# A change to a kernel

A Trainium2 kernel in raw Bass. Each change is traced through the code before it is run; then its result is given, and at the end why.

## The inputs

From the reference program:

~~~python
kernel_name = 'mk_vit_tower_cls_d1_tok_img1024_r4_911b40'
~~~

The reference program's inputs, by name, type and shape:

~~~text
x: float32 [32, 3, 256, 256]
cls_tok: float32 [1, 1, 256]
L0_tok_scharr: float32 [2, 1, 3, 3]
L0_attn_W1: float32 [256, 1024]
L0_attn_b1: float32 [1024]
L0_attn_W2: float32 [256, 256]
L0_attn_b2: float32 [256]
L0_attn_gamma: float32 [256]
L0_attn_beta: float32 [256]
L0_ffn_r1_w: float32 [128, 262]
L0_ffn_r1_b: float32 [128]
L0_ffn_r2_w: float32 [32, 128]
L0_ffn_w_up: float32 [32, 1024, 256]
L0_ffn_w_down: float32 [32, 256, 512]
L0_ffn_a_up: float32 [16, 256, 256]
L0_ffn_a_down: float32 [16, 256, 128]
~~~

## The kernel

This version passes the check below. Parts that the changes do not touch are left out, as marked.

~~~python
from contextlib import ExitStack
import numpy as np
import concourse.bass as bass
from concourse import mybir
P = 128
C3 = 3
D = 256
R = 256
S = R + 1
H = 16
DH = D // H
NE = 32
# ... lines 13 to 15 left out
AINTER = 128
NG = 16
SLOTS = 384
ROW = 260
LN_EPS = 1e-5
GRAY = (0.2989, 0.587, 0.114)
# ... lines 22 to 36 left out
CEM = CFI + 3
CIO = CEM + 96
CTN = CIO + 128
# ... lines 40 to 42 left out
NC_ = CRS + 1
def constants(nb):
# ... lines 45 to 75 left out
    c[:, CIO:CIO + 128] = np.arange(128)
# ... lines 77 to 80 left out
    for st in range(3):
        c[:, CFI + st] = nb * S + st * P + p
    return c
def build(nc, x, cls_rows, w1, b1uv, b1qk, w2, b2, gb, taps, r1w, r1s, r1b, r2w, wexp, consts, out,
          NB=32, CAP=321):
    f32, f32r, bf16, i32 = mybir.dt.float32, mybir.dt.float32r, mybir.dt.bfloat16, mybir.dt.int32
# ... lines 87 to 92 left out
    with ctx:
        names = set()
        def sb(name, shape, dt=f32):
            return ctx.enter_context(nc.sbuf_tensor(name, shape, dt))
        def sem(name):
            assert name not in names
            names.add(name)
            return ctx.enter_context(nc.semaphore(name))
# ... lines 101 to 105 left out
        cst = sb("cst", [P, NC_])
        ident = cst[:, CI:CI + 128]
# ... lines 108 to 111 left out
        slot_token = sb("slot_token", [P, 3 * NE], i32)
        pre_cls = sb("pre_cls", [P, P])
        ph1 = ExitStack()
        def s1(name, shape, dt=f32):
            return ph1.enter_context(nc.sbuf_tensor(name, shape, dt))
# ... lines 117 to 142 left out
        ps_av = [ctx.enter_context(nc.psum_tensor(f"ps_av{i}", [P, 512], f32)) for i in range(2)]
        ps_f = [ctx.enter_context(nc.psum_tensor(f"ps_f{i}", [P, 512], f32)) for i in range(2)]
        def wait(eng, s, value):
            if isinstance(value, int) and value <= 0:
                return
            eng.wait_ge(s, value)
        def mm3(o, lhs, rhs, first, last):
            lh, ll = lhs
            rh, rl = rhs
            nc.tensor.matmul(o, lh, rh, start=first, stop=False)
# ... lines 153 to 173 left out
        loaded, r1s_loaded, filled = sem("loaded"), sem("r1s_loaded"), sem("filled")
        su_dve, su_act, su_pool, su_pe = sem("su_dve"), sem("su_act"), sem("su_pool"), sem("su_pe")
        with nc.Block() as block:
            loads = [
                (cst[:, :], consts), (w1f, w1.rearrange("(k p) n -> p k n", p=P)), (w2f, w2.rearrange("(k p) n -> p k n", p=P)),
# ... lines 179 to 209 left out
            def _(dve):
# ... lines 211 to 219 left out
                nc.vector.tensor_copy(fill[:, :, ROW - 1].bitcast(i32), cst[:, CFI:CFI + 3])
# ... lines 221 to 223 left out
                link(nc.vector.tensor_scalar(clsn, clsf, mv["z"][:, 0, 0:1], rs["z"][:, 0:1], ALU.subtract, ALU.mult))
# ... lines 225 to 230 left out
                nc.vector.tensor_tensor(w1s[:, 1, :, :], w1f, w1s[:, 0, :, :].bitcast(f32), ALU.subtract)
                nc.vector.tensor_tensor(w2s[:, 1, :, :], w2g, w2s[:, 0, :, :].bitcast(f32), ALU.subtract)
                nc.vector.tensor_tensor(r1ws[:, 1, :, :], r1f, r1ws[:, 0, :, :].bitcast(f32), ALU.subtract)
                for dy in range(3):
                    for dx in range(3):
                        for o in range(2):
                            dst = bandf[0:96, dx, 64 * o:64 * o + 64]
                            shift = cst[0:96, CSH + 64 * dy:CSH + 64 * dy + 64]
# ... lines 239 to 245 left out
                nc.vector.tensor_tensor(band[:, 1, :, :], bandf[0:96], band[:, 0, :, :].bitcast(f32), ALU.subtract)
# ... lines 247 to 250 left out
                link(nc.vector.tensor_tensor(bias2[:, :], ps_av[0][:, 0:256], b2f, ALU.add))
                dve.wait_ge(su_act, 1)
                for m, src in enumerate((2, 0)):
                    for a in range(2):
                        last = nc.vector.tensor_scalar(kqf[:, m, a, :], cst[:, CMK + 128 * a:CMK + 128 * a + 128],
                                                       qkcf[:, src + a, 0:1], None, ALU.mult)
                dve.wait_ge(su_pool, 2)
                link(nc.vector.tensor_tensor(
                    vcf[0:96, :].rearrange("p (tl a x) -> p tl a x", tl=8, a=2)[:, :, :, 0:16],
                    cst[0:96, CMV:CMV + 512].rearrange("p (tl a x) -> p tl a x", tl=8, a=2)[:, :, :, 0:16],
# ... lines 261 to 264 left out
                nc.vector.tensor_tensor(kc[:, 1, :, :], kqf[:, 0, :, :], kc[:, 0, :, :].bitcast(f32), ALU.subtract)
                nc.vector.tensor_tensor(qc[:, 1, :, :], kqf[:, 1, :, :], qc[:, 0, :, :].bitcast(f32), ALU.subtract)
                vrow = vc[32:64, :, :].rearrange("p t c -> p (t c)")
                nc.vector.tensor_tensor(vrow, vcf[32:64, :], vrow.bitcast(f32), ALU.subtract)
                dve.wait_ge(r1s_loaded, 16)
                nc.vector.tensor_scalar(r1st[:, :], r1st[:, :], cst[0:96, CRS:CRS + 1], None, ALU.mult)
# ... lines 271 to 275 left out
            def _(pe):
# ... lines 277 to 288 left out
                for kt in range(2):
                    last = nc.tensor.matmul(ps_av[0][:, 0:256], betaf[:, kt, :], w2f[:, kt, :], start=kt == 0, stop=kt == 1)
                last.then_inc(su_pe, 1)
                pe.wait_ge(su_dve, 14)
                for a in range(2):
                    last = nc.tensor.matmul(ps_av[1][0:32, 0:16], qkcf[:, a, :], kqf[:, 0, a, 0:16], start=a == 0, stop=a == 1)
                last.then_inc(su_pe, 1)
            @block.scalar
            def _(act):
# ... lines 298 to 304 left out
                nc.scalar.activation(sccf[0:32, :], ps_av[1][0:32, 0:16], ACT.Silu).then_inc(su_act, 1)
# ... lines 306 to 337 left out
        x_loaded, gray_a, gray_sum, gray_hi, gray_split = (sem(n) for n in ("x_loaded", "gray_a", "gray_sum", "gray_hi", "gray_split"))
        halo_loaded, conv_done, abs_done, h0_done, h0b_done = (sem(n) for n in ("halo_loaded", "conv_done", "abs_done", "h0_done", "h0b_done"))
        stat_a, ve_a, rs_a, xn_done, xt_ps, xt_hi, xt_done = (sem(n) for n in ("stat_a", "ve_a", "rs_a", "xn_done", "xt_ps", "xt_hi", "xt_done"))
        qk_ps, qk_act, qk_hi, qk_lo, stacked, uv_ps, uv_sum, uv_act = (sem(n) for n in ("qk_ps", "qk_act", "qk_hi", "qk_lo", "stacked", "uv_ps", "uv_sum", "uv_act"))
        cls_ps, cls_act, cls_hi, cls_ready, scores, attn, av_ps, av_out = (sem(n) for n in ("cls_ps", "cls_act", "cls_hi", "cls_ready", "scores", "attn", "av_ps", "av_out"))
        va_done, va_sum, crow_done, crow_out, avt_ps, y_done = (sem(n) for n in ("va_done", "va_sum", "crow_done", "crow_out", "avt_ps", "y_done"))
        stat_z, ve_z, rs_z, z_done, zt_ps, zt_hi, zt_done, w2_ps, h2_done, h2_out = (sem(n) for n in ("stat_z", "ve_z", "rs_z", "z_done", "zt_ps", "zt_hi", "zt_done", "w2_ps", "h2_done", "h2_out"))
        stat_h, ve_h, rs_h, xf_done, xf_out, axf_done = (sem(n) for n in ("stat_h", "ve_h", "rs_h", "xf_done", "xf_out", "axf_done"))
        stat_x, mean_sq, var_sq, sq_root, st_done, xft_ps, xft_hi, xft_done, stt_done, r1_ps, pre_done = (sem(n) for n in ("stat_x", "mean_sq", "var_sq", "sq_root", "st_done", "xft_ps", "xft_hi", "xft_done", "stt_done", "r1_ps", "pre_done"))
        pre_out = sem("pre_out")
        bna, bnz, bnh, bnx = (sem(n) for n in ("bna", "bnz", "bnh", "bnx"))
        def has(m):
            return not isinstance(m, int) or 0 <= m < NB
# ... lines 351 to 363 left out
        def st_count(m):
            return av_count(m + 2, 1) if not isinstance(m, int) or m < NB - 2 else 4 * NB + m - (NB - 2) + 1
        UNITS = ["E", "A0", "D0", "D1", "B0", "B1", "B2", "D2", "A1", "B3", "D3", "G0", "B4", "D4"]
        LAG = {"E": 0, "G": -2, "D": -1, "B": 1, "A": 2}
        READ = {"E": (cls_act, 1, 1), "G0": (pre_done, 1, 1), "D0": (y_done, 2, 1), "D1": (y_done, 2, 2),
                "B0": (xt_done, 1, 1), "A0": (abs_done, 2, 1), "A1": (abs_done, 2, 2),
                "B1": (qk_act, 2, 1), "B2": (qk_act, 2, 2), "B3": (uv_sum, 2, 1), "B4": (uv_sum, 2, 2),
                "D2": (zt_done, 1, 1), "D3": (h2_done, 1, 1), "D4": (xft_done, 1, 1)}
# ... lines 372 to 388 left out
        def _(pe):
# ... lines 390 to 400 left out
            def transposes(n, unit, src, ready, value, done):
                pe.wait_ge(ready, value)
# ... lines 403 to 407 left out
                last.then_inc(done, 1)
# ... lines 409 to 426 left out
            def cls_scores(n, m):
# ... lines 428 to 430 left out
                for kind, st in ((0, kc), (1, qc)):
                    for a in range(2):
                        last = mm3(bank("E")[:, 256 * kind:256 * kind + 256], (st[:, 0, a, :], st[:, 1, a, :]),
# ... lines 434 to 444 left out
            def weighted(n, r, m, t):
# ... lines 446 to 454 left out
                o = ps_av[t % 2]
# ... lines 456 to 471 left out
            def body(n, r):
# ... lines 473 to 507 left out
                if has(e):
# ... lines 509 to 511 left out
                    for hf in range(2):
                        last = nc.tensor.transpose(ps_av[1][0:NST, 256 + 128 * hf:384 + 128 * hf], stats8[:, hf, :], ident)
# ... lines 514 to 551 left out
        def _(act):
            def body(n, r):
# ... lines 554 to 594 left out
                if has(gm):
                    act.wait_ge(x_loaded, 32 * (gm + 1))
                    wait(act, gray_split, gm)
                    nc.scalar.activation(g[:, :, :], xb[:, :, 0, :], ACT.Copy,
                                         scale=float(np.float32(GRAY[0]) / 2)).then_inc(gray_a, 1)
# ... lines 600 to 615 left out
                if has(e):
                    act.wait_ge(r1_ps, e + 1)
                    wait(act, pre_out, 16 * e)
                    nc.scalar.activation(pre[:, :], bank("G0")[:, 0:256], ACT.Copy).then_inc(pre_done, 1)
# ... lines 620 to 631 left out
        def _(dve):
# ... lines 633 to 642 left out
            def normalise(dst, src, k, done):
                nc.vector.tensor_scalar(dst[:, 0, :], src[:, 0, :], mv[k][:, 0, 0:1], rs[k][:, 0:1], ALU.subtract, ALU.mult)
                nc.vector.tensor_scalar(dst[:, 1, :], src[:, 1, :], mv[k][:, 1, 0:1], rs[k][:, 1:2], ALU.subtract,
                                        ALU.mult).then_inc(done, 1)
            def split_t(dst, src, m, hi, done):
                nc.vector.tensor_copy(dst[:, 0, :, :].rearrange("p k t -> p (k t)"), src).then_inc(hi, 1)
                dve.wait_ge(hi, m + 1)
                nc.vector.tensor_tensor(dst[:, 1, :, :].rearrange("p k t -> p (k t)"), src,
                                        dst[:, 0, :, :].rearrange("p k t -> p (k t)").bitcast(f32), ALU.subtract).then_inc(done, 1)
            def body(n, r):
                a, b, c, d, e, gm = n + 2, n + 1, n, n - 1, n - 2, n + 3
                if has(c):
# ... lines 655 to 658 left out
                    nc.vector.tensor_tensor(cls_s[64:96, :], clc[64:96, 0:256], cls_s[64:96, :].bitcast(f32),
                                            ALU.subtract).then_inc(cls_ready, 1)
# ... lines 661 to 679 left out
                if has(gm):
# ... lines 681 to 690 left out
                    nc.vector.tensor_tensor(ghl[:, 2:4, :], g[:, :, :], ghl[:, 0:2, :].bitcast(f32),
                                            ALU.subtract).then_inc(gray_split, 1)
                def av_read(t):
                    dve.wait_ge(av_ps, av_count(c, t))
                    if t == 0:
                        wait(dve, avt_ps, 2 * c)
                        wait(dve, va_sum, c)
                        nc.vector.tensor_tensor(
                            va[:, :, :].rearrange("p k (h d) -> p k h d", d=DH),
                            uv[r % 2][:, :, 256:512].rearrange("p k (h d) -> p k h d", d=DH),
                            ps_av[0][:, 256:288].rearrange("p (k h) -> p k h", k=2).unsqueeze(3).to_broadcast([P, 2, H, DH]),
                            ALU.mult).then_inc(va_done, 1)
                    nc.vector.tensor_copy(avs[:, t, :], ps_av[t % 2][:, 0:256]).then_inc(av_out, 1)
# ... lines 704 to 720 left out
                if has(e):
                    dve.wait_ge(av_ps, st_count(e))
                    nc.vector.tensor_copy(stt[0:NST, :], ps_av[1][0:NST, 256:512]).then_inc(stt_done, 1)
# ... lines 724 to 763 left out
                if has(c):
                    av_read(2)
                    wait(dve, crow_out, 16 * c)
                    nc.vector.tensor_copy(crow[0:1, :], ps_av[0][0:1, 256:512]).then_inc(crow_done, 1)
# ... lines 768 to 783 left out
        def _(pool):
            def rsqrt(k, ready, done, m):
                pool.wait_ge(ready, m + 1)
                nc.gpsimd.tensor_tensor(rs[k][:, :], ve[k][:, :], n05[:, 0:2], ALU.pow).then_inc(done, 1)
            def body(n, r):
# ... lines 789 to 796 left out
                if has(b):
                    for kind in range(2):
                        pool.wait_ge(qk_hi, 2 * b + kind + 1)
                        nc.gpsimd.tensor_tensor(qkl[:, 2 * kind:2 * kind + 2, :], qk[:, 2 * kind:2 * kind + 2, :],
                                                qkh[:, 2 * kind:2 * kind + 2, :].bitcast(f32), ALU.subtract).then_inc(qk_lo, 1)
# ... lines 802 to 816 left out
        def _(sp):
            def load_x(m):
                wait(sp, gray_split, m)
                for hf in range(2):
                    sp.dma_start(xb[:, hf, :, :], x[bass.ds(m, 1), :, hf * 128:hf * 128 + 128, :].rearrange(
                        "o c p w -> p (o c) w")).then_inc(x_loaded, 16)
            def body(n, r):
                a, b, c, d, e, gm = n + 2, n + 1, n, n - 1, n - 2, n + 3
                if isinstance(n, int) and n == -3:
                    load_x(0)
                nx = n + 4
                if has(nx) and (not isinstance(nx, int) or nx > 0):
                    load_x(nx)
                if has(b):
                    for kind, (dst, slots) in enumerate(((qs, "hhl"), (ks, "hlh"))):
                        sp.wait_ge(qk_hi, 2 * b + kind + 1)
                        sp.wait_ge(qk_lo, 2 * b + kind + 1)
                        for a2 in range(2):
                            for s, part in enumerate(slots):
# ... lines 836 to 838 left out
                                sp.dma_start(o.bitcast(f32), (qkh if part == "h" else qkl)[:, 2 * kind + a2, :].bitcast(f32)).then_inc(stacked, 16)
# ... lines 840 to 849 left out
                if has(d):
                    sp.wait_ge(h2_done, d + 1)
                    for hf in range(2):
                        sp.dma_start(out[bass.ds(d * S + 1 + 128 * hf, 128), :], h2[:, hf, :]).then_inc(h2_out, 16)
                    sp.wait_ge(xf_done, d + 1)
                    for hf in range(2):
                        sp.dma_start(token_rows[bass.ds(2 * d * P + hf * P, P), 0:D], xf[:, hf, :]).then_inc(xf_out, 16)
                if has(e):
                    sp.wait_ge(pre_done, e + 1)
                    sp.dma_start(pre_dram[bass.ds(e, 1), :, :].rearrange("o p t -> (o p) t"), pre[:, :]).then_inc(pre_out, 16)
                if has(c):
                    sp.wait_ge(crow_done, c + 1)
                    sp.dma_start(cls_av[bass.ds(c, 1), :], crow[0:1, :]).then_inc(crow_out, 16)
# ... lines 863 to 878 left out
        NQ = NT + 1
        hid = [at_all[:, 0:2].rearrange("p i a k q -> p (i a k q)"), at_all[:, 2:4].rearrange("p i a k q -> p (i a k q)"),
               h0b_all[:, :, :, :].rearrange("p i a q -> p (i a q)"), uv_all[:, :, :, :].rearrange("p i a q -> p (i a q)")]
        hid_load = [sem(f"hid_load{c}") for c in range(4)]
        hid_act = sem("hid_act")
# ... lines 884 to 887 left out
        cls_load, ct_dve, ct_pe, ct_pool, ct_act, cls_var, cls_out = (sem(n) for n in ("cls_load", "ct_dve", "ct_pe", "ct_pool", "ct_act", "cls_var", "cls_out"))
# ... lines 889 to 904 left out
        def _(dve):
# ... lines 906 to 917 left out
            link(nc.vector.tensor_scalar(z[B, 0, :], y[B, 0, :], mv["z"][B, 0, 0:1], rs["z"][B, 0:1], ALU.subtract, ALU.mult), Z_)
# ... lines 919 to 921 left out
            link(nc.vector.tensor_tensor(zt[:, 1, :, 0:128], zps, zt[:, 0, :, 0:128].bitcast(f32), ALU.subtract), ZT_)
# ... lines 923 to 927 left out
            link(nc.vector.tensor_scalar(xf[B, 0, :], h2[B, 0, :], mv["h"][B, 0, 0:1], rs["h"][B, 0:1], ALU.subtract, ALU.mult), XF_)
# ... lines 929 to 944 left out
            nc.vector.tensor_tensor(xft[:, 1, :, 0:128], zps, xft[:, 0, :, 0:128].bitcast(f32), ALU.subtract)
            link(nc.vector.tensor_copy(stt[0:NST, 0:128], ps_av[0][0:NST, 0:128]), XT_)
# ... lines 947 to 972 left out
        def _(pe):
# ... lines 974 to 993 left out
            nc.tensor.transpose(ps_av[0][0:NST, 0:128], stats8[:, 0, :], ident).then_inc(ct_pe, 1)
# ... lines 995 to 1001 left out
            nc.tensor.matmul(ps_av[1][:, 0:NE], pre_cls[:, :], r2w_sb[:, :], start=True, stop=True)
        classes.close()
        ph1.close()
        WAU = 2 * 2 * INTER
        WDN = WAU + 2 * 2 * AINTER
        WCOL = WDN + 5 * D
        WMID = WDN // 2
        raw_stack = ExitStack()
        raw = [raw_stack.enter_context(nc.sbuf_tensor(f"raw{i}", [P, WCOL], f32)) for i in range(2)]
        up_load = [sem("up_load0"), sem("up_load1")]
        down_load = [sem("down_load0"), sem("down_load1")]
        router = ExitStack()
        def s2(name, shape, dt=f32):
            return router.enter_context(nc.sbuf_tensor(name, shape, dt))
        prob = s2("prob", [P, NQ, NE])
        work = s2("work", [P, NQ, NE])
        first = s2("first", [P, NQ, NE])
# ... lines 1019 to 1027 left out
        slot_i = [s2(f"slot_i{k}", [P, NQ], i32) for k in range(2)]
        hi_i = [s2(f"hi_i{k}", [P, NQ], i32) for k in range(2)]
        lo_i = [s2(f"lo_i{k}", [P, NQ], i32) for k in range(2)]
# ... lines 1031 to 1043 left out
        cut = s2("cut", [P, 1], i32)
        cand = s2("cand", [P, 1], i32)
        bitf = s2("bitf", [P, 1])
        biti = s2("biti", [P, 1], i32)
        base = s2("base", [P, 1], i32)
# ... lines 1049 to 1051 left out
        takei = s2("takei", [P, 1], i32)
# ... lines 1053 to 1055 left out
        banks = [ps_av[0], ps_av[1], ps_f[0], ps_f[1]]
        iota_m = cst[:, CIE:CIE + NE].unsqueeze(1).to_broadcast([P, NQ, NE])
# ... lines 1058 to 1063 left out
        rt_act, rt_pe, rt_dve, rt_pool, sign_done, signs, meta_out = (sem(n) for n in ("rt_act", "rt_pe", "rt_dve", "rt_pool", "sign_done", "signs", "meta_out"))
# ... lines 1065 to 1077 left out
        def _(sp):
            for m in range(2):
                sp.dma_start(raw[m][:, 0:WDN], wexp[m, :, 0:WDN]).then_inc(up_load[m], 16)
            sp.dma_start(raw[0][:, WDN:WCOL], wexp[0, :, WDN:WCOL]).then_inc(down_load[0], 16)
# ... lines 1082 to 1087 left out
        def _(act):
            act.wait_ge(rt_dve, D_LOG)
            nc.scalar.activation(prob[:, :, :], work[:, :, :], ACT.Exp).then_inc(rt_act, 1)
            def sign(b):
                act.wait_ge(rt_dve, b * PER + D_SEA)
                nc.scalar.activation(sgn[:, :], score_e[:, SCV:CH], ACT.Sign, bias=cand[:, 0:1].bitcast(f32), scale=-1.0).then_inc(sign_done, 1)
                act.wait_ge(sign_done, b + 1)
                nc.scalar.activation(above[:, SCV:CH], sgn[:, :], ACT.Sign, bias=halves[:, 0:1], scale=-1.0,
# ... lines 1096 to 1100 left out
            for k in range(2):
                act.wait_ge(rt_dve, D_HOT + 2 * k + 1)
                nc.scalar.activation(hi_p[k][:, :, :], at_hi[k][:, :, :], ACT.Copy, scale=cst[:, CP1:CP1 + 1]).then_inc(rt_act, 1)
        @block.tensor
        def _(pe):
# ... lines 1106 to 1111 left out
            nc.tensor.matmul(ps_s[0][:, 0, 0, 0:JN], clsk[0:32, :], cst[0:32, CTJ:CTJ + JN], start=True, stop=True).then_inc(rt_pe, 1)
            def total(b):
                pe.wait_ge(rt_dve, b * PER + (D_SEA + 1))
                nc.tensor.matmul(ps_s[1][:, 0, 0, 0:1], cst[:, CBE:CBE + 128], cnt[:, 0:1], start=True, stop=False)
                pe.wait_ge(signs, b + 1)
                nc.tensor.matmul(ps_s[1][:, 0, 0, 0:1], cst[:, CBH:CBH + 128], cnt_act[:, 0:1], start=False, stop=True).then_inc(rt_pe, 1)
# ... lines 1118 to 1122 left out
            nc.tensor.matmul(ps_s[1][:, 0, 0, 0:1], cst[:, CBE:CBE + 128], cnt[:, 1:2], start=True, stop=True)
            nc.tensor.matmul(ps_s[1][:, 0, 0, 1:2], cst[:, CLE:CLE + 128], cnt[:, 2:3], start=True, stop=True).then_inc(rt_pe, 1)
            pe.wait_ge(rt_dve, D_SEL)
            nc.tensor.matmul(ps_s[1][:, 0, 0, 2:3], cst[:, CLE:CLE + 128], cnt[:, 3:4], start=True, stop=True).then_inc(rt_pe, 1)
# ... lines 1127 to 1131 left out
            nc.tensor.matmul(ps_av[0][0:NB, 0:NE], clsk[:, 0:NB], cst[:, CBE:CBE + NE], start=True, stop=True).then_inc(rt_pe, 1)
            for k in range(2):
                pe.wait_ge(rt_dve, D_HOT + 2 * k + 2)
                for half, (rhs, ready, count) in enumerate(((hi_p[k], rt_act, 2 + k), (hi_t[k], rt_pool, k + 1))):
                    pe.wait_ge(ready, count)
# ... lines 1137 to 1141 left out
        def _(dve):
# ... lines 1143 to 1151 left out
            link(nc.vector.tensor_reduce(top[:, NT:NQ], ps_av[1][:, 0:NE], AX.X, ALU.max))
            for k, n in groups:
                nc.vector.tensor_tensor(work[:, 32 * k:32 * k + n, :], tiles(k, n),
                                        top[:, 32 * k:32 * k + n].unsqueeze(2).to_broadcast([P, n, NE]), ALU.subtract)
            link(nc.vector.tensor_tensor(work[:, NT, :], ps_av[1][:, 0:NE], top[:, NT:NQ].to_broadcast([P, NE]), ALU.subtract), D_LOG)
# ... lines 1157 to 1161 left out
            link(nc.vector.tensor_tensor(work[:, :, :], prob[:, :, :], wide(v1), ALU.is_equal))
            link(nc.vector.tensor_tensor(work[:, :, :], work[:, :, :], iota_m, ALU.mult))
            link(nc.vector.tensor_reduce(e0m[:, :], work[:, :, :], AX.X, ALU.min))
            link(nc.vector.tensor_tensor(first[:, :, :], iota_m, wide(e0m), ALU.is_equal))
            link(nc.vector.scalar_tensor_tensor(flat(score_t), flat(first), -2.0, flat(prob), ALU.mult, ALU.add))
            link(nc.vector.tensor_reduce(v2[:, :], score_t[:, :, :], AX.X, ALU.max))
            link(nc.vector.tensor_tensor(work[:, :, :], score_t[:, :, :], wide(v2), ALU.is_equal))
            link(nc.vector.tensor_tensor(work[:, :, :], work[:, :, :], iota_m, ALU.mult))
            link(nc.vector.tensor_reduce(e1m[:, :], work[:, :, :], AX.X, ALU.min))
            link(nc.vector.tensor_tensor(second[:, :, :], iota_m, wide(e1m), ALU.is_equal))
            link(nc.vector.tensor_tensor(work[:, :, :], first[:, :, :], second[:, :, :], ALU.add))
# ... lines 1173 to 1176 left out
            nc.vector.tensor_copy(meta[:, :, 3].bitcast(i32), cst[:, CTI:CTI + NQ])
# ... lines 1178 to 1180 left out
            link(nc.vector.tensor_tensor(clsk[0:32, :].rearrange("p (c e) -> p c e", c=4),
                                         score_t[0:32, NT, :].unsqueeze(1).to_broadcast([32, 4, NE]),
                                         cst[0:32, CTK:CTK + 4].unsqueeze(2).to_broadcast([32, 4, NE]), ALU.mult), D_SE)
# ... lines 1184 to 1212 left out
            link(nc.vector.tensor_scalar(level[:, :], score_e[:, :], cut[:, 0:1].bitcast(f32), None, ALU.is_equal, ALU.add,
# ... lines 1214 to 1221 left out
            link(nc.vector.tensor_copy(lim[:, 2:3], ps_s[1][:, 0, 0, 2:3]))
            link(nc.vector.tensor_tensor_scan(rank[:, :], above[:, :], above[:, :], lim[:, 2:3], ALU.add, ALU.bypass))
            link(nc.vector.scalar_tensor_tensor(level[:, :], rank[:, :], cst[:, CSB:CSB + 1], above[:, :], ALU.add, ALU.mult))
            link(nc.vector.tensor_tensor(clsk[:, 0:NB].rearrange("p (c j) -> p c j", c=4),
                                         level[:, :].rearrange("p (j s) -> p j s", s=S)[:, :, 0].unsqueeze(1).to_broadcast([P, 4, JN]),
                                         cst[:, CTM:CTM + NB].rearrange("p (c j) -> p c j", c=4), ALU.mult), D_V)
            dve.wait_ge(rt_pe, P_V)
            for onehot, wk in ((first, work), (second, prob)):
                for g_, n in groups:
                    nc.vector.tensor_tensor(wk[:, 32 * g_:32 * g_ + n, :], tiles(g_, n), onehot[:, 32 * g_:32 * g_ + n, :], ALU.mult)
                last = nc.vector.tensor_tensor(wk[0:NB, NT, :], ps_av[0][0:NB, 0:NE], onehot[0:NB, NT, :], ALU.mult)
            link(last)
            for k, wk in enumerate((work, prob)):
                nc.vector.tensor_reduce(slot_f[k][:, 0:NT], wk[:, 0:NT, :], AX.X, ALU.add)
                last = nc.vector.tensor_reduce(v1[0:NB, k:k + 1], wk[0:NB, NT, :], AX.X, ALU.add)
            link(last)
            for k in range(2):
                nc.vector.tensor_scalar(slot_f[k][:, 0:NT], slot_f[k][:, 0:NT], float(OOB), None, ALU.add)
                last = nc.vector.tensor_scalar(slot_f[k][0:NB, NT:NQ], v1[0:NB, k:k + 1], float(OOB), None, ALU.add)
            link(last)
            for k in range(2):
                last = nc.vector.tensor_copy(slot_i[k][:, :], slot_f[k][:, :])
            link(last)
            for k in range(2):
                nc.vector.tensor_scalar(hi_i[k][:, :], slot_i[k][:, :], 7, None, ALU.arith_shift_right)
                last = nc.vector.tensor_scalar(lo_i[k][:, :], slot_i[k][:, :], P - 1, None, ALU.bitwise_and)
            link(last)
            for k in range(2):
                nc.vector.tensor_copy(slot_hi[k][:, :], hi_i[k][:, :])
                last = nc.vector.tensor_copy(slot_lo[k][:, :], lo_i[k][:, :])
            link(last, D_HOT)
            for k in range(2):
                link(nc.vector.tensor_tensor(at_hi[k][:, :, :], cst[:, CIO:CIO + 3 * NE].unsqueeze(1).to_broadcast([P, NQ, 3 * NE]),
                                             slot_hi[k][:, :].unsqueeze(2).to_broadcast([P, NQ, 3 * NE]), ALU.is_equal))
                link(nc.vector.tensor_tensor(at_lo[k][:, :, :], cst[:, CIO:CIO + P].unsqueeze(1).to_broadcast([P, NQ, P]),
                                             slot_lo[k][:, :].unsqueeze(2).to_broadcast([P, NQ, P]), ALU.is_equal))
            dve.wait_ge(rt_pe, P_INV)
            nc.vector.tensor_scalar(vacant[:, :], ps_f[0][:, 0:3 * NE], 0.0, None, ALU.is_equal)
            link(nc.vector.tensor_scalar(source[:, :], ps_f[1][:, 0:3 * NE], float(P), -1.0, ALU.mult, ALU.add))
            nc.vector.tensor_tensor(vacant[:, :], vacant[:, :], cst[:, CEM:CEM + 3 * NE], ALU.mult)
            link(nc.vector.tensor_tensor(source[:, :], source[:, :], ps_f[0][:, 0:3 * NE], ALU.add))
            link(nc.vector.tensor_tensor(slot_token[:, :], source[:, :], vacant[:, :], ALU.add))
        @block.gpsimd
        def _(pool):
            for k in range(2):
                pool.wait_ge(rt_dve, D_HOT + 2 * k + 1)
                nc.gpsimd.tensor_tensor(hi_t[k][:, :, :], at_hi[k][:, :, :],
                                        cst[:, CTN:CTN + NQ].unsqueeze(2).to_broadcast([P, NQ, 3 * NE]), ALU.mult).then_inc(rt_pool, 1)
        block_stack.close()
        router.close()
        CW = CAP + CAP % 2
        slot_tiles = [(s0, min(P, CW - s0)) for s0 in range(0, CW, P)]
        ST = len(slot_tiles)
        experts = ExitStack()
        def s3(name, shape, dt=f32):
            return experts.enter_context(nc.sbuf_tensor(name, shape, dt))
        whi = [s3(f"whi{i}", [P, WCOL], f32r) for i in range(2)]
        wlo = [s3(f"wlo{i}", [P, WCOL], f32r) for i in range(2)]
        xe = [s3(f"xe{i}", [P, ST, ROW]) for i in range(2)]
        xet = [s3(f"xet{i}", [P, 2, 2, CW], f32r) for i in range(2)]
        hs = [s3(f"hs{i}", [P, 2, 5, CW], f32r) for i in range(2)]
        sg = [s3(f"sg{i}", [P, CW]) for i in range(2)]
        hm = [s3(f"hm{i}", [P, CW]) for i in range(2)]
        ye = [s3(f"ye{i}", [P, ST, D]) for i in range(2)]
        weight = [s3(f"weight{i}", [P, ST]) for i in range(2)]
        is0 = [s3(f"is0{i}", [P, ST]) for i in range(2)]
        wd = [s3(f"wd{i}", [P, ST]) for i in range(2)]
# ... lines 1289 to 1300 stand in the diff
            for n in range(-1, 4):
                body(n, n % 2)
            with eng.Fori(0, (NE - 8) // 2) as i:
                for k in range(2):
                    body(i * 2 + (4 + k), k)
            for n in range(NE - 4, NE + 1):
                body(n, n % 2)
        block_stack = ExitStack()
        block = block_stack.enter_context(nc.Block())
        def load_count(m, r, per):
            return (m // 2 + 1) * per if isinstance(m, int) else (m + (2 - r)) * (per // 2)
        @block.sync
# ... lines 1313 to 1323 stand in the diff
                    load_down(n + 1, 1 - r)
                load_up(n + 3, 1 - r)
            expert_steps(sp, body)
        @block.tensor
# ... lines 1328 to 1335 stand in the diff
                for part in range(2):
                    for kt in range(2):
                        if j < 4:
                            col = kt * 1024 + part * INTER + j * 128
                        else:
                            col = WAU + kt * 2 * AINTER + part * AINTER
                        last = mm3(ps_s[b][:, part, :, :].rearrange("p k q -> p (k q)")[:, 0:CW],
                                   (whi[r][:, col:col + 128], wlo[r][:, col:col + 128]),
# ... lines 1344 to 1352 stand in the diff
                        col = WDN + j * D
                        last = mm3(ps_av[(ST * r + st) % 2][0:w, 0:D], (hs[r][:, 0, j, s0:s0 + w], hs[r][:, 1, j, s0:s0 + w]),
                                   (whi[r][:, col:col + D], wlo[r][:, col:col + D]), j == 0, j == 4)
                    last.then_inc(down_ps, 1)
            def body(n, r):
                if there(n):
                    up(n, r, 0)
                    up(n, r, 1)
                if there(n + 1):
                    pe.wait_ge(xe_load[1 - r], load_count(n + 1, 1 - r, 16 * ST))
                    wait(pe, xet_done, n + 1)
                    for kt in range(2):
                        for st, (s0, w) in enumerate(slot_tiles):
                            last = nc.tensor.transpose(ps_f[kt][:, s0:s0 + w], xe[1 - r][0:w, st, kt * 128:kt * 128 + 128], ident[0:w, 0:w])
                    last.then_inc(xet_ps, 1)
                if there(n - 1):
                    down(n - 1, 1 - r)
# ... lines 1370 to 1376 stand in the diff
        def _(act):
            def gate(n, r, j):
                act.wait_ge(up_ps, 5 * n + j + 1)
# ... lines 1380 to 1416 stand in the diff
            def hidden(n, r, j):
                b = (5 * r + j) % 2
                dve.wait_ge(gate_act, 5 * n + j + 1)
                wait(dve, down_ps, ST * (n - 1))
                o = ps_s[b][:, 1, :, :].rearrange("p k q -> p (k q)")[:, 0:CW]
                wait(dve, h_lo, 5 * n + j - 1)
                if j < 4:
# ... lines 1424 to 1448 stand in the diff
                if there(n):
                    hidden(n, r, 0)
                    hidden(n, r, 1)
                if there(n + 1):
                    dve.wait_ge(xet_ps, n + 2)
                    for kt in range(2):
                        last = nc.vector.tensor_copy(xet[1 - r][:, 0, kt, :], ps_f[kt][:, 0:CW])
                    last.then_inc(xet_hi, 1)
                    dve.wait_ge(xet_hi, n + 2)
# ... lines 1458 to 1476 stand in the diff
        def _(pool):
            last_row = pool.to_reg(NTOK + SLOTS - 1)
            last_token = pool.to_reg(NQ * P + SLOTS - 1)
            def carry(count):
                wait(pool, carried, count)
                nc.gpsimd.tensor_tensor(spare[:, :], ident[0:1, 0:1], ident[0:1, 0:1], ALU.add).then_inc(carried, 1)
            def adds_before(n):
                return max(0, n) if isinstance(n, int) else n
            def gathers_before(n):
                return min(NE, n + 2) if isinstance(n, int) else n + 2
            def gather(m, r):
                first = 3 * m if isinstance(m, int) else bass.ds(3 * m, ST)
                places = slot_token[:, first:first + ST] if isinstance(m, int) else slot_token[:, first]
                nc.gpsimd.tensor_copy(which[r][:, :], places).then_inc(which_ready, 1)
                pool.wait_ge(which_ready, m + 1)
                wait(pool, xet_ps, m - 1)
                wait(pool, w_ready, m - 1)
                wait(pool, tok_ready, m - 1)
                carry(m if isinstance(m, int) and m < 2 else m + ST * adds_before(m - 2))
                for st in range(ST):
                    nc.gpsimd.indirect_dma_start(
                        out=xe[r][:, st, :], out_offset=None, in_=token_rows,
                        in_offset=bass.IndirectOffsetOnAxis(ap=which[r][:, st:st + 1], axis=0),
                        bounds_check=last_token, oob_is_err=True).then_inc(xe_load[r], 16)
            def body(n, r):
# ... lines 1502 to 1512 stand in the diff
                    for st, (s0, w) in enumerate(slot_tiles):
                        pool.wait_ge(ye_done, ST * (n - 1) + st + 1)
                        carry(ST * (n - 1) + st + gathers_before(n))
                        nc.gpsimd.indirect_dma_start(
                            out=out, out_offset=bass.IndirectOffsetOnAxis(ap=tok[1 - r][0:w, st:st + 1], axis=0),
                            in_=ye[1 - r][0:w, st, :], in_offset=None, bounds_check=last_row, oob_is_err=True,
                            compute_op=ALU.add).then_inc(added, 16)
                if there(n + 2) and (not isinstance(n, int) or n >= 0):
                    gather(n + 2, r)
            expert_steps(pool, body)
            pool.wait_ge(added, 16 * ST * NE)
        block_stack.close()
        experts.close()
        raw_stack.close()
def layouts(x, cls_tok, scharr, W1, b1, W2, b2, gamma, beta, r1_w, r1_b, r2_w, w_up, w_down, a_up, a_down):
    def by_lane(t):
        return t.reshape(t.shape[:-1] + (2, H // 2, DH)).swapaxes(-1, -2).reshape(t.shape[:-1] + (D,))
    def spread(t):
        return np.broadcast_to(t.reshape(1, -1), (P, t.size))
    def k_tiles(t):
        e, o, i = t.shape
        return t.transpose(0, 2, 1).reshape(e, i // P, P, o).transpose(0, 2, 1, 3).reshape(e, P, i // P * o)
    def two(t):
        return np.repeat(t, NE // NG, 0)
    arrays = dict(
        x=x, cls_rows=spread(cls_tok),
        w1=np.concatenate([W1[:, 0:2 * D], by_lane(W1[:, 2 * D:3 * D]), by_lane(W1[:, 3 * D:4 * D])], 1),
        b1uv=spread(b1[0:2 * D]),
        b1qk=np.concatenate([by_lane(b1[2 * D:3 * D]), by_lane(b1[3 * D:4 * D])]).reshape(4, P).T,
        w2=W2, b2=spread(b2),
        gb=np.concatenate([gamma.reshape(2, P).T, beta.reshape(2, P).T], 1),
        taps=spread(scharr), r1w=r1_w.T[0:D], r1s=r1_w.T[D:], r1b=r1_b.reshape(HID, 1), r2w=r2_w.T,
        wexp=np.concatenate([k_tiles(w_up), two(k_tiles(a_up)), k_tiles(w_down), two(k_tiles(a_down))], 2),
        consts=constants(x.shape[0]))
    return {k: np.ascontiguousarray(v) for k, v in arrays.items()}
def kernel(x, cls_tok, L0_tok_scharr, L0_attn_W1, L0_attn_b1, L0_attn_W2, L0_attn_b2, L0_attn_gamma, L0_attn_beta,
           L0_ffn_r1_w, L0_ffn_r1_b, L0_ffn_r2_w, L0_ffn_w_up, L0_ffn_w_down, L0_ffn_a_up, L0_ffn_a_down):
    import concourse.bacc as bacc
    from concourse.bass_utils import run_bass_kernel_spmd
    given = (x, cls_tok, L0_tok_scharr, L0_attn_W1, L0_attn_b1, L0_attn_W2, L0_attn_b2, L0_attn_gamma, L0_attn_beta,
             L0_ffn_r1_w, L0_ffn_r1_b, L0_ffn_r2_w, L0_ffn_w_up, L0_ffn_w_down, L0_ffn_a_up, L0_ffn_a_down)
    laid = layouts(*[np.asarray(t) for t in given])
    nb = laid["x"].shape[0]
    nc = bacc.Bacc("TRN2", target_bir_lowering=False, num_devices=1)
    arrays, args = {}, []
    for name, a in laid.items():
        arrays[f"in_{name}"] = a
        args.append(nc.dram_tensor(f"in_{name}", a.shape, mybir.dt.from_np(a.dtype), kind="ExternalInput").ap())
    args.append(nc.dram_tensor("out_rows", [nb * S + SLOTS, D], mybir.dt.float32, kind="ExternalOutput").ap())
    build(nc, *args, NB=nb, CAP=int(CAP_FACTOR * nb * S / NE))
    r = run_bass_kernel_spmd(nc, [arrays], core_ids=[0])
    return r.results[0]["out_rows"][0:nb * S].reshape(nb, S, D)
~~~

## The check

Each version is built for the chip and then run in the instruction-level simulator with its race detector on. The run must end, and the outputs must be finite and agree with the reference within bounds. A version can fail by a data race, a semaphore race, a deadlock, NaN or inf, wrong values, a read of memory that it has not written, or a refusal by the build. The simulator fills memory that was never written with NaN and refuses most reads of bytes that still belong to an earlier tile.

## Change 1, to the kernel above

~~~diff
--- before.py
+++ after.py
@@ -1289,12 +1289,15 @@
         which = [s3(f"which{i}", [P, ST], i32) for i in range(2)]
         tok = [s3(f"tok{i}", [P, ST], i32) for i in range(2)]
         spare = s3("spare_pool", [1, 1])
-        enum = s3("enum", [P, 1])
         xe_load = [sem("xe_load0"), sem("xe_load1")]
         w_hi_up, w_hi_dn, w_lo_up, w_lo_dn, xet_ps, xet_hi, xet_done = (sem(n) for n in ("w_hi_up", "w_hi_dn", "w_lo_up", "w_lo_dn", "xet_ps", "xet_hi", "xet_done"))
         up_ps, gate_act, h_done, h_hi, h_lo, down_ps, ye_done = (sem(n) for n in ("up_ps", "gate_act", "h_done", "h_hi", "h_lo", "down_ps", "ye_done"))
-        is_first, w_diff, w_part, w_ready, tok_ready, added = (sem(n) for n in ("is_first", "w_diff", "w_part", "w_ready", "tok_ready", "added"))
-        enum_set, carried, which_ready = sem("enum_set"), sem("carried"), sem("which_ready")
+        w_part, w_ready, tok_ready, added = (sem(n) for n in ("w_part", "w_ready", "tok_ready", "added"))
+        carried, which_ready = sem("carried"), sem("which_ready")
+        UPP, DNP = 4, 2
+        WPC = WDN // UPP
+        up_piece = [(WPC * i, WPC * i + WPC) for i in range(UPP)]
+        dn_piece = [(WDN + 640 * i, WDN + 640 * i + 640) for i in range(DNP)]
         def there(m):
             return not isinstance(m, int) or 0 <= m < NE
         def expert_steps(eng, body):
@@ -1313,11 +1316,11 @@
         def _(sp):
             def load_up(m, r):
                 if there(m):
-                    wait(sp, w_lo_up, 2 * (m - 1))
+                    wait(sp, w_lo_up, UPP * (m - 1))
                     sp.dma_start(raw[r][:, 0:WDN], wexp[bass.ds(m, 1), :, 0:WDN].rearrange("o p w -> (o p) w")).then_inc(up_load[r], 16)
             def load_down(m, r):
                 if there(m):
-                    wait(sp, w_lo_dn, m - 1)
+                    wait(sp, w_lo_dn, DNP * (m - 1))
                     sp.dma_start(raw[r][:, WDN:WCOL], wexp[bass.ds(m, 1), :, WDN:WCOL].rearrange("o p w -> (o p) w")).then_inc(down_load[r], 16)
             def body(n, r):
                 if not isinstance(n, int) or n >= 0:
@@ -1328,8 +1331,8 @@
         def _(pe):
             def up(n, r, j):
                 if j == 0:
-                    pe.wait_ge(w_hi_up, 2 * n + 2)
-                    pe.wait_ge(w_lo_up, 2 * n + 2)
+                    pe.wait_ge(w_hi_up, UPP * (n + 1))
+                    pe.wait_ge(w_lo_up, UPP * (n + 1))
                     pe.wait_ge(xet_done, n + 1)
                 b = (5 * r + j) % 2
                 wait(pe, h_done, 5 * n + j - 1)
@@ -1344,9 +1347,10 @@
                                    (xet[r][:, 0, kt, :], xet[r][:, 1, kt, :]), kt == 0, kt == 1)
                 last.then_inc(up_ps, 1)
             def down(m, r):
+                pe.wait_ge(h_hi, 5 * m + 5)
                 pe.wait_ge(h_lo, 5 * m + 5)
-                pe.wait_ge(w_hi_dn, m + 1)
-                pe.wait_ge(w_lo_dn, m + 1)
+                pe.wait_ge(w_hi_dn, DNP * (m + 1))
+                pe.wait_ge(w_lo_dn, DNP * (m + 1))
                 for st, (s0, w) in enumerate(slot_tiles):
                     wait(pe, ye_done, ST * m + st - 1)
                     for j in range(5):
@@ -1370,7 +1374,6 @@
                 if there(n):
                     up(n, r, 2)
                     up(n, r, 3)
-                if there(n):
                     up(n, r, 4)
             expert_steps(pe, body)
         @block.scalar
@@ -1380,37 +1383,57 @@
                 wait(act, h_done, 5 * n + j - 1)
                 b = (5 * r + j) % 2
                 nc.scalar.activation(sg[b][:, :], ps_s[b][:, 0, :, :].rearrange("p k q -> p (k q)")[:, 0:CW], ACT.Silu).then_inc(gate_act, 1)
-            def split(m, r, part):
+            def hidden_hi(n, r, j):
+                act.wait_ge(h_done, 5 * n + j + 1)
+                wait(act, down_ps, ST * (n - 1))
+                nc.scalar.activation(hs[r][:, 0, j, :], hm[(5 * r + j) % 2][:, :], ACT.Copy).then_inc(h_hi, 1)
+            def split_up(m, r, k):
                 if not there(m):
                     return
-                if part == 0:
+                if k == 0:
                     act.wait_ge(up_load[r], load_count(m, r, 16))
                     wait(act, up_ps, 5 * (m - 1))
-                if part == 2:
+                lo, hi = up_piece[k]
+                nc.scalar.activation(whi[r][:, lo:hi], raw[r][:, lo:hi], ACT.Copy).then_inc(w_hi_up, 1)
+            def split_down(m, r, k):
+                if not there(m):
+                    return
+                if k == 0:
                     act.wait_ge(down_load[r], load_count(m, r, 16))
                     wait(act, down_ps, ST * (m - 1))
-                lo, hi = ((0, WMID), (WMID, WDN), (WDN, WCOL))[part]
-                nc.scalar.activation(whi[r][:, lo:hi], raw[r][:, lo:hi], ACT.Copy).then_inc(w_hi_dn if part == 2 else w_hi_up, 1)
+                lo, hi = dn_piece[k]
+                nc.scalar.activation(whi[r][:, lo:hi], raw[r][:, lo:hi], ACT.Copy).then_inc(w_hi_dn, 1)
+            def weigh(m, r, st):
+                if not there(m):
+                    return
+                if st == 0:
+                    act.wait_ge(w_ready, m + 1)
+                    wait(act, added, 16 * ST * (m - 1))
+                w = slot_tiles[st][1]
+                act.wait_ge(down_ps, ST * m + st + 1)
+                nc.scalar.activation(ye[r][0:w, st, :], ps_av[(ST * r + st) % 2][0:w, 0:D], ACT.Copy,
+                                     scale=weight[r][0:w, st:st + 1]).then_inc(ye_done, 1)
             def body(n, r):
-                split(n + 1, 1 - r, 0)
                 if there(n):
-                    gate(n, r, 0)
-                split(n + 1, 1 - r, 1)
+                    for j in range(2):
+                        gate(n, r, j)
+                        hidden_hi(n, r, j)
+                split_up(n + 1, 1 - r, 0)
+                split_up(n + 1, 1 - r, 1)
+                weigh(n - 1, 1 - r, 0)
+                split_up(n + 1, 1 - r, 2)
+                split_up(n + 1, 1 - r, 3)
+                weigh(n - 1, 1 - r, 1)
+                split_down(n, r, 0)
+                weigh(n - 1, 1 - r, 2)
+                split_down(n, r, 1)
                 if there(n):
-                    gate(n, r, 1)
-                split(n, r, 2)
-                if there(n - 1):
-                    act.wait_ge(w_ready, n)
-                    wait(act, added, 16 * ST * (n - 2))
-                    for st, (s0, w) in enumerate(slot_tiles):
-                        act.wait_ge(down_ps, ST * (n - 1) + st + 1)
-                        nc.scalar.activation(ye[1 - r][0:w, st, :], ps_av[(ST * (1 - r) + st) % 2][0:w, 0:D], ACT.Copy,
-                                             scale=weight[1 - r][0:w, st:st + 1]).then_inc(ye_done, 1)
-                if there(n):
-                    gate(n, r, 2)
-                if there(n):
-                    gate(n, r, 3)
-                    gate(n, r, 4)
+                    for j in range(2, 5):
+                        gate(n, r, j)
+                        hidden_hi(n, r, j)
+                    wait(act, added, 16 * ST * (n - 1))
+                    act.wait_ge(xe_load[r], load_count(n, r, 16 * ST))
+                    nc.scalar.activation(tok[r][:, :], xe[r][:, :, D + 3].bitcast(i32), ACT.Copy).then_inc(tok_ready, 1)
             expert_steps(act, body)
         @block.vector
         def _(dve):
@@ -1424,25 +1447,18 @@
                     nc.vector.tensor_tensor(hm[b][:, :], o, sg[b][:, :], ALU.mult).then_inc(h_done, 1)
                 else:
                     nc.vector.scalar_tensor_tensor(hm[b][:, :], o, 0.05, sg[b][:, :], ALU.mult, ALU.mult).then_inc(h_done, 1)
-                dve.wait_ge(h_done, 5 * n + j + 1)
-                nc.vector.tensor_copy(hs[r][:, 0, j, :], hm[b][:, :]).then_inc(h_hi, 1)
                 dve.wait_ge(h_hi, 5 * n + j + 1)
                 nc.vector.tensor_tensor(hs[r][:, 1, j, :], hm[b][:, :], hs[r][:, 0, j, :].bitcast(f32), ALU.subtract).then_inc(h_lo, 1)
+            def split_lo(piece, done, ready, count, r):
+                lo, hi = piece
+                dve.wait_ge(ready, count)
+                nc.vector.tensor_tensor(wlo[r][:, lo:hi], raw[r][:, lo:hi], whi[r][:, lo:hi].bitcast(f32), ALU.subtract).then_inc(done, 1)
             def row_weight(m, r):
                 dve.wait_ge(xe_load[r], load_count(m, r, 16 * ST))
-                if not isinstance(m, int) or m > 0:
-                    wait(dve, w_ready, m)
-                    nc.vector.tensor_scalar(enum[:, :], enum[:, :], 1.0, None, ALU.add).then_inc(enum_set, 1)
-                else:
-                    nc.vector.memset(enum[:, :], 0.0).then_inc(enum_set, 1)
-                dve.wait_ge(enum_set, m + 1)
                 wait(dve, ye_done, ST * (m - 1))
-                nc.vector.tensor_scalar(is0[r][:, :], xe[r][:, :, D + 2], enum[:, 0:1], None, ALU.is_equal).then_inc(is_first, 1)
-                dve.wait_ge(is_first, m + 1)
-                nc.vector.tensor_scalar(wd[r][:, :], is0[r][:, :], -1.0, 1.0, ALU.mult, ALU.add).then_inc(w_diff, 1)
-                dve.wait_ge(w_diff, m + 1)
-                nc.vector.tensor_tensor(is0[r][:, :], is0[r][:, :], xe[r][:, :, D], ALU.mult)
-                nc.vector.tensor_tensor(wd[r][:, :], wd[r][:, :], xe[r][:, :, D + 1], ALU.mult).then_inc(w_part, 1)
+                mine = cst[:, CIO + m:CIO + m + 1] if isinstance(m, int) else cst[:, bass.ds(m + CIO, 1)]
+                nc.vector.scalar_tensor_tensor(is0[r][:, :], xe[r][:, :, D + 2], mine, xe[r][:, :, D], ALU.is_equal, ALU.mult)
+                nc.vector.scalar_tensor_tensor(wd[r][:, :], xe[r][:, :, D + 2], mine, xe[r][:, :, D + 1], ALU.not_equal, ALU.mult).then_inc(w_part, 1)
                 dve.wait_ge(w_part, m + 1)
                 nc.vector.tensor_tensor(weight[r][:, :], is0[r][:, :], wd[r][:, :], ALU.add).then_inc(w_ready, 1)
             def body(n, r):
@@ -1458,19 +1474,16 @@
                     for kt in range(2):
                         last = nc.vector.tensor_tensor(xet[1 - r][:, 1, kt, :], ps_f[kt][:, 0:CW], xet[1 - r][:, 0, kt, :].bitcast(f32), ALU.subtract)
                     last.then_inc(xet_done, 1)
+                    for k in range(UPP):
+                        split_lo(up_piece[k], w_lo_up, w_hi_up, UPP * (n + 1) + k + 1, 1 - r)
                 if there(n):
-                    dve.wait_ge(w_hi_dn, n + 1)
-                    nc.vector.tensor_tensor(wlo[r][:, WDN:WCOL], raw[r][:, WDN:WCOL], whi[r][:, WDN:WCOL].bitcast(f32),
-                                            ALU.subtract).then_inc(w_lo_dn, 1)
-                    hidden(n, r, 2)
+                    for k in range(DNP):
+                        split_lo(dn_piece[k], w_lo_dn, w_hi_dn, DNP * n + k + 1, r)
                 if there(n + 1):
                     row_weight(n + 1, 1 - r)
                 if there(n):
+                    hidden(n, r, 2)
                     hidden(n, r, 3)
-                if there(n + 1):
-                    wait(dve, added, 16 * ST * n)
-                    nc.vector.tensor_copy(tok[1 - r][:, :], xe[1 - r][:, :, D + 3].bitcast(i32)).then_inc(tok_ready, 1)
-                if there(n):
                     hidden(n, r, 4)
             expert_steps(dve, body)
         @block.gpsimd
@@ -1502,11 +1515,6 @@
                 if isinstance(n, int) and n == -1:
                     gather(0, 0)
                     gather(1, 1)
-                if there(n + 1):
-                    for part, (lo, hi) in enumerate(((0, WMID), (WMID, WDN))):
-                        pool.wait_ge(w_hi_up, 2 * (n + 1) + part + 1)
-                        nc.gpsimd.tensor_tensor(wlo[1 - r][:, lo:hi], raw[1 - r][:, lo:hi], whi[1 - r][:, lo:hi].bitcast(f32),
-                                                ALU.subtract).then_inc(w_lo_up, 1)
                 if there(n - 1):
                     pool.wait_ge(tok_ready, n)
                     wait(pool, added, 16 * ST * (n - 1))
~~~

### Trace

1. The diff, in order.
- Allocations: `enum`, `is_first`, `w_diff` and `enum_set` go; `UPP, DNP = 4, 2`, `WPC`, `up_piece` and `dn_piece` come.
- sp: `load_up` and `load_down` wait counts are rescaled to 4 and 2 per expert.
- PE: weight waits are rescaled; `down` gains a wait on `h_hi`; two `if there(n)` merge.
- act: `hidden_hi` writes `hs[r][:, 0, j, :]`; the splits become pieces; `weigh` is interleaved; `tok` is written here.
- DVE: the hi copy goes; `split_lo` writes all of `wlo`; `row_weight` uses `mine` from `cst`; the tok copy goes.
- pool: the up-part `wlo` subtraction goes.

2. Piece bounds. `kt * 1024` in `up` fits INTER = 512, so `WAU` = 2048, `WDN` = 2048 + 4·128 = 2560, and `WCOL` = 2560 + 1280 = 3840. Up pieces are 640 wide and end at 2560. Down pieces are 2560..3200 and 3200..3840. Nothing is left uncovered or written twice. With CAP 321, `CW` is 322 and `ST` is 3 with widths 128, 128 and 66, so the three fixed `weigh` calls match `slot_tiles`.

3. Can `raw` be overwritten too early? `load_up(m)` waits for `w_lo_up` ≥ 4(m-1), which is every piece through expert m-2, the last user of `raw[m%2]`. Each lo piece first waits for its hi piece, so act's read is covered too. For m = 2 (n = -1) the wait is 4; for m = 31 it is 120. `load_down(m)` waits for 2(m-1): 0 for m = 1 and 2 for m = 2. Both cover their reader.

4. Reuse of `whi` and `wlo`. `split_up(n+1)` waits for `up_ps` ≥ 5n, all five matmul groups of expert n-1. DVE's lo piece waits for `w_hi_up` ≥ 4(n+1)+k+1, given after that wait, so its write is ordered behind the PE reads. For down, act waits for `down_ps` ≥ 3(n-1), which is expert n-2, and the lo piece inherits the order.

5. `hm` now has an act reader. Could DVE rewrite `hm[b]` under it? Item q = 5n+j writes `hm` after `wait(dve, h_lo, 5 * n + j - 1)`, so item q-2 has its lo part. That lo part waited for `h_hi` of the same item, which is act's finished read. The removed DVE wait on `h_done` is replaced by the longer chain: act waits for `h_done` ≥ q+1, copies, increments `h_hi`; DVE waits for that. `hs` hi is written after `down_ps` ≥ 3(n-1), so expert n-2's `down` is over. PE `down(m)` waits for both 5m+5 counts.

6. Deadlock, start. At n = -1 (r = 1) pool gathers 0 and 1; PE transposes expert 0; act does `split_up(0, 0, k)`, its counts at most 0 skipped; DVE makes `xet[0]`, four lo pieces and `row_weight(0, 0)`. At n = 0, PE `up` waits for 4 and 4, both met. Act and DVE alternate on items 0 and 1, then act gives the four up pieces of expert 1 and two down pieces of expert 0. DVE takes them in the same order.

7. Deadlock, middle, n = 10. DVE stalls for `w_hi_up` 44+k+1. Act has `weigh(9, 1, 0)` between pieces 1 and 2: it needs `w_ready` ≥ 10 (DVE body 9) and `down_ps` ≥ 28. PE reaches `down(9)` after `up` 0 and 1 and the transposes of expert 11. The transposes need `gather(11)`, issued in pool body 9 after `tok_ready` ≥ 10, given at the end of act body 9. `down(9)` needs `h_hi` and `h_lo` 50 and the down splits 20, all from body 9. Tile st = 2 needs `ye_done` ≥ 28, given by the first `weigh`. Act then gives down pieces 21 and 22; DVE's `row_weight(11)` needs `ye_done` ≥ 30, which act gives before `gate(n, r, 2)`. No cycle closes.

8. Is the later tok copy a cycle with pool? Pool body n first scatters n-1, needing `tok_ready` ≥ n from act body n-1, and `ye_done` from act body n. Its `gather(n+2)` waits for `tok_ready` ≥ n+1, end of act body n. That point needs `added` ≥ 48(n-1), scatters through n-2, issued in pool body n-1. For n = 0 and 1 that wait vanishes. At the end, `body(32)` does only `down(31)`, three weighs and the scatter, with `tok_ready` 32 from body 31.

9. `tok` and `xe` hazards. `tok[r]` was last read by scatter n-2, closed by the same `added` wait. Its `xe[r]` input is waited for with `load_count(n, r, 48)`: n = 0 gives 48, n = 5 gives 144, and symbolic n = 6 gives 8·24 = 192. `gather(n+2)` cannot refill `xe[r]` before `tok_ready`, so no later increment can meet this wait. Scatter n-1 follows pool's `added` ≥ 48(n-1), so partial counts do not mix. Copy through fp32 is exact: tokens stay near 8,600, far below 2^24.

10. `row_weight` lost `wait(dve, w_ready, m)`. Is reuse of `is0`, `wd` and `weight` still ordered? `ye_done` ≥ 3(m-1) means `weigh(m-2)` finished, and that one waited for `w_ready` ≥ m-1, the completed sum of expert m-2. The two products finish in issue order (the Trainium skill's PSUM page calls the Vector queue strict FIFO, though it warns elsewhere that a same-engine read needs a semaphore), and the sum waits for `w_part` ≥ m+1 on the second.
To be exact: FIFO of the queue alone does not prove completion of the first product; with the wait for `w_part` ≥ m+1 on the second it does. The Vector engine takes its operations in order, so the increment on the second product, once waited for, covers the first as well.

11. Values: column `CIO + m` holds m, since `c[:, CIO:CIO + 128] = np.arange(128)`. (D+2 == m)·D and (D+2 != m)·(D+1) equal the old is0 and 1-is0 products. Both tensor inputs start on partition 0, and `mine` is [P, 1] fp32. In the Fori body it has a register offset; `slot_token[:, first]` shows such an offset on a tensor operand, but no printed line shows one as a pointer scalar. The Trainium skill does not say whether the build takes that.

12. PSUM: gate reads bank part 0 and DVE part 1 of `ps_s[b]`, DVE only after `gate_act`. `weigh` keeps the old bank choice and PE keeps its `ye_done` wait. Removed names have no printed reader, and SBUF use shrinks.

13. Weighing: no race, cycle or wrong count was found. The riskiest new access is act's read of `hm`, closed by the `h_lo` wait ahead of the rewrite together with `dve.wait_ge(h_hi, 5 * n + j + 1)`. The residue is the register-offset scalar `mine`, which the build could refuse. The forecast is a pass.

Verdict before the run: it passes the check (chance of passing: 82 in 100).

### Result

The version failed with a data race.

~~~text
RaceCondition: Single-core race (core 0)
WRITE(which0) without proper synchronization with prior op READ(which0) that updates xe_load0 to 16, but this WRITE only waited on xe_load0 >= 0.
Prior Instruction I-10615 :  PL DMACopy out=[dt.float32@xe0_set:[[780, 128], [1, 260]]] in=[dt.float32@token_rows_set:[[260, 8704], [1, 260]], dt.int32@which0_set:[[3, 128], [1, 1]], R[Pool_val_8703_10610]] queue=qPoolDynamic mode=Copy oob_is_err=True cce_op=AluOpType.bypass single_packet=False ant_dge_precooked=False  update:S[xe_load0]+=16
Current Instruction I-10625 :  PL TensorCopy out=[dt.int32@which0_set:[[3, 128], [1, 3]]] in=[dt.int32@slot_token_set+6:[[96, 128], [1, 3]]]  update:S[which_ready]++1
~~~

## Trying a fix

The message sets the Pool copy into `which0` against a gather on `xe_load0` that still reads `which0` as its offsets. The prior operation is a DMA of `gather(0, 0)`; the current one reads `slot_token` from column 6, so it is `gather(2, 0)` in body 0. There the scatter is skipped, and `gather` puts its waits after the copy. The deleted Pool loop supplied the order: `w_hi_up` of part 1 came after `gate(0, 0, 0)`, hence after `up`, the transposes and `xe_load[0]` at 48. From body 1 on, `ye_done` still supplies it. A repair must put the completed gather m-2 before the copy. `wait(pool, xet_ps, m - 1)`, already required three lines later, does so when moved up, for both buffers and every m.

~~~diff
--- before.py
+++ after.py
@@ -1501,7 +1501,7 @@
                 first = 3 * m if isinstance(m, int) else bass.ds(3 * m, ST)
                 places = slot_token[:, first:first + ST] if isinstance(m, int) else slot_token[:, first]
+                wait(pool, xet_ps, m - 1)
                 nc.gpsimd.tensor_copy(which[r][:, :], places).then_inc(which_ready, 1)
                 pool.wait_ge(which_ready, m + 1)
-                wait(pool, xet_ps, m - 1)
                 wait(pool, w_ready, m - 1)
                 wait(pool, tok_ready, m - 1)
~~~

For m = 2 the copy now waits for `xet_ps` of 1, given after PE saw 48 on `xe_load[0]`, so all three DMAs have read `which0`. For m = 0 and 1 the wait vanishes. No count changes and no new cycle arises, since the same wait already preceded the gathers. The remaining risk is a second fault hidden by this one, in the moved token copy or the register-offset scalar; the counts recounted for both hold. Chance of passing: 86 in 100.

The patched version passed the check.

The run bears out the cause: with the `xet_ps` wait moved up, the race is gone and none shows behind it. This cures the fault (not run on a chip) and keeps the whole change. Pool's copy can no longer run ahead of the transposes of expert m-2; a wait on `xe_load[r]` before the copy would ask for no transposes. One slip: the wait stood two lines below the copy, not "three lines later".

## Why change 1 failed

The rule comes from the message: the offsets of an indirect DMA are operands of it, and their buffer is free for a new write only after a wait or an explicit drain that covers the DMA's completion, directly or through other engines. Issue order on Pool's queue does not give that. Before the change the `w_hi_up` waits protected the copy at n = 0, by accident of their place in act's program.

Harm on a chip is unclear: Q7 cores build the descriptors of such a DMA, so the offsets may already be consumed by the time of the copy, and the `which_ready` wait in `gather(1, 1)` may separate the two as well (not run).

The trace in hindsight. No step visited the `which` buffers. Step 1 recorded "the up-part `wlo` subtraction goes" without its two `w_hi_up` waits, and steps 8 and 9 followed pool's body only for `tok` and `xe`. Reading `gather` from its first line, with pool's body at n = 0, would have shown a write ahead of every wait. Step 13's weighing missed this race, and its forecast of a pass was wrong.

Step 7 misplaces one source: `w_ready` ≥ 10 comes from `row_weight(9)`, which DVE runs in body 8, not in body 9. The earlier source leaves that step's conclusion unharmed. The counts in steps 3, 5 and 9 hold. Step 11's doubt about the register-offset scalar `mine` was not borne out: the failing version built and reached the simulator, and the patched version keeps `mine` and passes. Step 10's order of the two products before the sum rests on the wait for `w_part` ≥ m+1 on the second.

To carry over. When a compute block is moved off a queue, list the waits that leave with it and trace, in every iteration and with care in the first ones, where other branches are off, whether each later write on that queue still follows completion of any DMA that reads the same buffer, index operands included.
